# A change to a kernel

A Trainium2 kernel in raw Bass. Each change is traced through the code before it is run; then its result is given, and at the end why.

## The inputs

From the reference program:

~~~python
kernel_name = 'mk_early_fusion_d1_tok_img768_r4_623f56'
~~~

The reference program's inputs, by name, type and shape:

~~~text
x: float32 [32, 3, 112, 112]
txt: float32 [32, 32, 192]
L0_tok_pl_w: float32 [192, 3, 16, 16]
L0_tok_pl_b: float32 [192]
L0_tok_pl_dw: float32 [192, 1, 3, 3]
L0_tok_pl_pw: float32 [192, 192, 1, 1]
L0_tok_pl_pwb: float32 [192]
L0_tok_pg_w1: float32 [192, 768, 1, 1]
L0_tok_pg_b1: float32 [192]
L0_tok_pg_dw: float32 [192, 1, 3, 3]
L0_tok_pg_pw: float32 [192, 192, 1, 1]
L0_tok_pg_pwb: float32 [192]
L0_tok_pg_w2: float32 [192, 192, 1, 1]
L0_tok_pg_b2: float32 [192]
L0_tok_alpha: float32 [1, 192, 1, 1]
L0_tok_f1_dw: float32 [192, 1, 3, 3]
L0_tok_f1_pw: float32 [192, 192, 1, 1]
L0_tok_f1_pwb: float32 [192]
L0_tok_f2_dw: float32 [192, 1, 3, 3]
L0_tok_f2_pw: float32 [192, 192, 1, 1]
L0_tok_f2_pwb: float32 [192]
L0_tok_f3_dw: float32 [192, 1, 3, 3]
L0_tok_f3_pw: float32 [192, 192, 1, 1]
L0_tok_f3_pwb: float32 [192]
L0_tok_ln_g: float32 [192]
L0_tok_ln_b: float32 [192]
L0_tok_cls: float32 [1, 1, 192]
L0_attn_w_norm1: float32 [192]
L0_attn_W_in: float32 [384, 192]
L0_attn_W_gate: float32 [384, 192]
L0_attn_W_xproj: float32 [128, 384]
L0_attn_W_dt: float32 [384, 96]
L0_attn_b_dt: float32 [384]
L0_attn_A_log: float32 [384, 16]
L0_attn_D_skip: float32 [384]
L0_attn_W_out: float32 [192, 384]
L0_attn_w_ffn_norm: float32 [192]
L0_attn_W_up: float32 [512, 192]
L0_attn_W_gate_ffn: float32 [512, 192]
L0_attn_W_down: float32 [192, 512]
L0_ffn_ln1_g: float32 [192]
L0_ffn_ln1_b: float32 [192]
L0_ffn_in_proj_w: float32 [576, 192]
L0_ffn_in_proj_b: float32 [576]
L0_ffn_out_proj_w: float32 [192, 192]
L0_ffn_out_proj_b: float32 [192]
L0_ffn_ln2_g: float32 [192]
L0_ffn_ln2_b: float32 [192]
L0_ffn_router_w: float32 [8, 192]
L0_ffn_router_b: float32 [8]
L0_ffn_w1: float32 [8, 192, 768]
L0_ffn_b1: float32 [8, 768]
L0_ffn_w2: float32 [8, 768, 192]
L0_ffn_b2: float32 [8, 192]
~~~

## The kernel

This version passes the check below. Parts that the changes do not touch are left out, as marked.

~~~python
import itertools
from contextlib import ExitStack
import numpy as np
import concourse.bass as bass
from concourse import mybir
F32 = mybir.dt.float32
BF16 = mybir.dt.bfloat16
I32 = mybir.dt.int32
ALU = mybir.AluOpType
ACT = mybir.ActivationFunctionType
AX = mybir.AxisListType
B = 32
D = 192
HD = D // 2
# ... lines 15 to 17 left out
S = 1 + PATCHES + TXT
# ... lines 19 to 23 left out
    def __init__(self, eng, sem, base=0):
        self.eng, self.sem, self.base, self.n = eng, sem, base, 0
# ... lines 26 to 33 left out
def stack(base, *tensors):
    at = {}
    for name, size in tensors:
        at[name] = base
        base += -(-size // 32) * 32
    return at, base
# ... lines 40 to 42 left out
V_PL_PWB = 84
V_PG_PWB = 86
# ... lines 45 to 54 left out
V_B_DT = 108
# ... lines 56 to 59 left out
V_N = 121
CH = 4
# ... lines 62 to 69 left out
def tokenizer(nc, ctx, at, ps, H, vec, ident, eye, xcol, w_pl, w_pg, had, pw_mix, w96, vecs, pwb_row, lng_row, lnb_row, cls_row, txt):
    if True:
        def sb(name, shape, dt=F32):
            return nc.alloc_sbuf_tensor_at(name, shape, dt, offset=at[name])
        sems = []
        def sem(name):
            sems.append(ctx.enter_context(nc.semaphore(name)))
            return sems[-1]
# ... lines 78 to 252 left out
        def scalar(act, tail):
# ... lines 254 to 291 left out
            for w in range(WAVES):
# ... lines 293 to 305 left out
                if w < CH:
# ... lines 307 to 310 left out
                    for k in range(2):
                        act.activation(L2[:, k, w, :], psA[0:HD, k, 0:NP], ACT.Identity,
                                       bias=vec[0:HD, V_PL_PWB + k:V_PL_PWB + k + 1])
                        i = act.activation(LS[:, k, :], psA[0:HD, k, 0:NP], ACT.Identity,
                                           bias=gate[:, 6 + k:7 + k], scale=gate[:, 2 + k:3 + k])
                    i.then_inc(s_lev, 1)
                    act.wait_ge(s_g, w + 1)
                    for k in range(2):
                        i = act.activation(G2[:, k, :], psB[0:HD, k, 0:NP], ACT.Gelu,
                                           bias=vec[0:HD, V_PG_PWB + k:V_PG_PWB + k + 1])
                    i.then_inc(s_gev, 1)
                    act.wait_ge(s_w2, w + 1)
                    for k in range(2):
                        i = act.activation(TG[:, k, :], psA[0:HD, k, 0:NP], ACT.Identity,
                                           bias=gate[:, 4 + k:5 + k], scale=gate[:, k:k + 1])
# ... lines 326 to 334 left out
                if 0 <= w - 2 < CH:
# ... lines 336 to 339 left out
                    for k in range(2):
                        i = act.activation(R2[:, k, :], psA[0:HD, k, 0:NP], ACT.Relu,
                                           bias=vec[0:HD, V_F2_B + k:V_F2_B + k + 1])
                    i.then_inc(s_r2, 1)
        def vector(v, tail):
# ... lines 345 to 352 left out
            def take_rows(c):
                for n in range(c * IM // 2, (c + 1) * IM // 2):
                    v.wait_ge(s_f[2], n + 1)
                    v.tensor_tensor(T0[:, 2 * n:2 * n + 2, :], f3_bank[n % 3].rearrange("p (j c) -> p j c", j=2),
                                    rows[:, 0:1, :].broadcast_to([PATCHES, 2, D]), ALU.add).then_inc(s_t0, 1)
# ... lines 358 to 365 left out
            def norm_rows(c):
# ... lines 367 to 373 left out
                v.tensor_tensor(t, t, rows[:, 2:3, :].broadcast_to([PATCHES, IM, D]), ALU.add).then_inc(s_t1, 1)
# ... lines 375 to 409 left out
        def gpsimd(g, tail):
# ... lines 411 to 417 left out
            def add_up(k, w):
                n = tiles_before(w, k)
                out = DF[k][:, 1, 0:ROWS, :]
                for t in range(1, 9):
                    if t > 1:
                        g.wait_ge(s_sum, 8 * n + t - 1)
                    g.wait_ge(s_prod, 9 * n + t + 1)
                    a = prod[:, 9 * n % PRODUCTS] if t == 1 else out
                    g.tensor_tensor(out, a, prod[:, (9 * n + t) % PRODUCTS], ALU.add).then_inc(s_sum, 1)
# ... lines 427 to 456 left out
        tok = Stage()
        tok.sync, tok.tensor, tok.scalar, tok.vector, tok.gpsimd, tok.sems = sync, tensor, scalar, vector, gpsimd, sems
        tok.s_out, tok.s_cls, tok.s_t0, tok.s_lr, tok.s_sum, tok.s_dwf, tok.s_t1 = s_out, s_cls, s_t0, s_lr, s_sum, s_dwf, s_t1
        return tok
G = 4
N = G * S
ROUNDS = B // G
INNER = 384
NI = INNER // 128
STATE = 16
FFN = 512
NF = FFN // 128
EXPERTS = 8
TILES = B * S * 2 // 128 + EXPERTS - 1
RW = 208
CAP = -(-B * S // 128) * 128
BUCKET_ROWS = EXPERTS * CAP + 8 * 128
def at_least(eng, sem, value):
    if not isinstance(value, int) or value > 0:
        eng.wait_ge(sem, value)
HEADS = 12
DH = 16
DFF = 768
KF = DFF // 128
U32 = mybir.dt.uint32
GROUPS = ((0, 8), (8, 28), (28, 32))
def attention_front(nc, ctx, at, ps, H, vec, ident, w_qk, w_v, w_ao, w_r, rows_c, cst):
    def sb(name, shape, dt=F32):
        return nc.alloc_sbuf_tensor_at(name, shape, dt, offset=at[name])
    def sem(name):
        return ctx.enter_context(nc.semaphore(name))
# ... lines 488 to 495 left out
    s_w = sem("c_w"); s_cst = sem("c_cst"); s_qb = sem("c_qb"); s_x2 = sem("c_x2s"); s_tr = sem("c_tr"); s_x2T = sem("c_x2T")
# ... lines 497 to 499 left out
    def loads(sp):
        for dst, src in ((wqk, w_qk), (wv, w_v), (wao, w_ao), (wr, w_r), (cs, cst)):
            sp.dma_start(dst[:], src).then_inc(s_w, 16)
        sp.dma_start(bro[:], rows_c.rearrange("(a n) -> a n", a=1).broadcast_to([S, 2 * D + EXPERTS])).then_inc(s_w, 16)
    def fills(g):
        g.memset(nh[:], -0.5).then_inc(s_nh, 1)
        g.memset(V[:], 1.0).then_inc(s_cst, 1)
        g.memset(kB[:], 0.0).then_inc(s_cst, 1)
        g.memset(XS[:], 0.0).then_inc(s_cst, 1)
        g.memset(inc[:], 0.0).then_inc(s_cst, 1)
        g.wait_ge(s_nh, 1)
    def stats(v, own, n):
# ... lines 512 to 519 left out
        v.tensor_scalar(root[:, 1, a:b], mv[:, a:b, 1], 1.0 + 1e-5, 1e-5 * 1e-5, ALU.mult, ALU.add).then_inc(s_var, 1)
# ... lines 521 to 545 left out
    def scale_bias(act):
        act.activation(qb[:], vec[:, V_QB:V_QB + 3], ACT.Copy, scale=0.25).then_inc(s_qb, 1)
        act.wait_ge(s_qb, 1)
    def keep_rows(act, j, place):
        for k in range(2):
            act.wait_ge(s_tr, j * 2 + (k + 1))
            act.activation(x2T[:, k, :], ps[0:HD, place(f"RT{k}"), 0:N], ACT.Identity, bias=vec[0:HD, V_LN1_B + k:V_LN1_B + k + 1],
                           scale=vec[0:HD, V_LN1_G + k:V_LN1_G + k + 1]).then_inc(s_x2T, 1)
# ... lines 554 to 576 left out
    fr.s_w, fr.s_cst, fr.s_x2, fr.s_tr, fr.s_x2T, fr.s_q, fr.s_k, fr.s_qT, fr.s_kT, fr.s_v, fr.s_V, fr.s_r1 = (
        s_w, s_cst, s_x2, s_tr, s_x2T, s_q, s_k, s_qT, s_kT, s_v, s_V, s_r1)
    fr.loads, fr.fills, fr.stats, fr.roots, fr.rows_in, fr.turn, fr.project, fr.values = loads, fills, stats, roots, rows_in, turn, project, values
    fr.scale_bias, fr.keep_rows, fr.keep_queries, fr.keep_keys, fr.keep_values, fr.place = (
        scale_bias, keep_rows, keep_queries, keep_keys, keep_values, lambda name: BANKS[name])
    return fr
def mamba(nc, ctx, block, at, ps, tok, fr, H, vec, ident, w_zg, w_x, w_dt, a_log, w_o, w_ug, w_dn, onehot, b_d, xs):
    if True:
        def sb(name, shape, dt=F32):
# ... lines 586 to 591 stand in the diff
        wo = sb("wo", [128, NI, D]); wug = sb("wug", [HD, 2, 2, FFN]); wdn = sb("wdn", [128, NF, D])
        A = sb("A", [128, NI, STATE])
        oh = sb("oh", [HD, 2 * STATE]); sel = sb("sel", [HD, STATE, 128], BF16)
        zero = sb("b_zero", [128, RW])
        s_w = sem("b_w"); s_wA = sem("b_wA"); s_wo = sem("b_wo"); s_wug = sem("b_wug"); s_cst = sem("b_cst"); s_zero = sem("b_zs"); s_zf = sem("b_zf")
        s_own = sem("b_own"); s_left = sem("b_left"); s_var = sem("b_var"); s_root = sem("b_roots"); s_nh = sem("b_nhs"); nh = sb("b_nh", [S, 2, IM])
        RING = 4
        LONG = 4
# ... lines 600 to 607 stand in the diff
        y = sb("y", [128, NI * N]); x1 = sb("x1", [S, G, D]); hf = sb("hf", [S, G, D]); hfT = sb("hfT", [HD, 2, N])
        th = sb("th", [128, 2, N]); av = sb("av", [128, NF, N])
        ss = sb("b_ss", [S, G]); ms = sb("b_ms", [S, G]); rr = sb("b_rr", [S, G])
        SIDE, SIDE0, BANK_A, BANK_C, BANK_Y = 2, 6, 0, 2, 4
        HALF = NI * N // 2
        GROUP = 4
        s_A = sem("b_A"); s_A2 = sem("b_A2"); s_r1 = sem("b_r1s")
        s_hn = sem("b_hn"); s_tr = sem("b_tr"); s_hT = sem("b_hT"); s_gt = sem("b_gt"); s_zi = sem("b_zi")
        s_sg = sem("b_sg"); s_z = sem("b_z"); s_xp = [sem("b_xp0"), sem("b_xp1")]; s_dtin = sem("b_dtin"); s_hi = sem("b_hi")
# ... lines 617 to 623 stand in the diff
        def f2(t):
            return t.rearrange("p a b -> p (a b)")
        NONE = (None, 2, None, 0, 0)
        SIDE_TILES = [("O0", 0, s_x1, 2, 1), ("O1", 0, s_x1, 2, 2), ("RT0", 1, s_hT, 2, 1), ("RT1", 1, s_hT, 2, 2),
                      ("RG0", 1, s_z, 3, 1), ("RI0", 1, s_z, 3, 1), ("RG1", 1, s_z, 3, 2), ("RI1", 1, s_z, 3, 2),
                      ("RG2", 1, s_z, 3, 3), ("RI2", 1, s_z, 3, 3), ("X1", 1, s_R, 1, 1), ("X0", 1, s_dtin, 1, 1),
# ... lines 630 to 634 left out
        def bank(name):
            return SIDE0 + PLACE[name] % SIDE
        WIDE = {f"{w_}{m}": BANK_Y + (2 * m + k) % 4 for m in range(FFN // 128) for k, w_ in enumerate("GU")}
        WIDE.update(N0=BANK_Y, N1=BANK_Y + 1)
# ... lines 639 to 642 left out
        def program(engine, scan_first, step, pre, post, ending, side_first=False, done=(), late=lambda: None):
# ... lines 644 to 668 left out
        def _(sp):
            def tail(point):
                if point == "stages over":
                    for dst, src in ((wzg, w_zg), (wx, w_x), (wdt, w_dt), (oh, onehot)):
# ... lines 673 to 677 left out
            tok.sync(sp, tail)
            for j in range(ROUNDS):
                par = j % 2
                sp.wait_ge(s_Bs, j + 1)
                if j >= 2:
                    sp.wait_ge(s_bx, (j - 1) * STATE)
                sp.dma_start(b_d[par], Bs[:]).then_inc(s_bd, 16)
                sp.wait_ge(s_bd, 16 * (j + 1))
                for g in range(STATE // GROUP):
# ... lines 687 to 692 stand in the diff
                    sp.wait_ge(s_zero, 1)
                    sp.wait_ge(s_left, 4)
                    for s_ in tok.sems:
                        sp.sem_clear(s_)
                part = BUCKET_ROWS // ROUNDS
                sp.dma_start(xs[j * part:(j + 1) * part, :].rearrange("(n p) c -> p n c", p=128),
# ... lines 699 to 704 stand in the diff
            sp.wait_ge(s_zf, 16 * ROUNDS)
        @block.tensor
        def _(pe):
            def free(name, mine, other):
                n = PLACE[name]
                side = SIDE_TILES[n][1]
                for back in range(1, len(SIDE_TILES) // SIDE + 1):
                    k = n - SIDE * back
                    _, kind, s_free, per, at = SIDE_TILES[k]
                    index = mine if kind == side else other
                    if kind == 2 or index is None:
                        continue
                    if k < 0:
                        index = index - 1
                    if not isinstance(index, int) or index >= 0:
                        pe.wait_ge(s_free, index * per + at)
# ... lines 721 to 728 left out
            def step_size(name, m, j, other):
                free(name, j, other)
                pe.matmul(ps[:, bank(name), 0:N], wdt[:, m * 128:(m + 1) * 128], dtin[:], start=True, stop=True).then_inc(s_dtp, 1)
            def pre(j, par, s, other):
# ... lines 733 to 735 left out
                if s in (3, 4, 5):
                    m = s - 3
                    if m == 0:
                        pe.wait_ge(s_cst, 1)
# ... lines 740 to 760 left out
            def post(p, par, s, other):
                if s in (1, 2):
                    h = s - 1
                    if h == 0:
                        pe.wait_ge(s_y, p + 1)
# ... lines 766 to 788 left out
                if s in (14, 15):
# ... lines 790 to 793 left out
                        free(f"N{h}", p, other)
                    for q in range(2):
                        c = (2 * h + q) * S
                        for k in range(NF):
# ... lines 798 to 808 stand in the diff
                pe.sem_inc(s_left, 1)
                pe.wait_ge(s_cst, 3)
# ... lines 811 to 817 stand in the diff
                    mm = pe.matmul(ps[:, BANK_Y + h, 0:HALF], ident[:], f2(hs[:, s % LONG])[:, h * HALF:(h + 1) * HALF],
# ... lines 819 to 826 stand in the diff
                pe.wait_ge(s_wug, 16)
            EARLY = (2, 3, 4)
            def tail(point):
                for s in EARLY:
# ... lines 831 to 856 left out
            tok.tensor(pe, tail)
            program(pe, first, step, pre, post, ending, side_first=True, done=EARLY, late=late)
        @block.scalar
        def _(act):
# ... lines 861 to 871 stand in the diff
                    if isinstance(j, int) and j == 0:
                        act.wait_ge(s_r1, 1)
                    for q in range(G):
                        h_, b = rows_of(j, q)
                        a = act.activation(hn[:, q, :], h_, ACT.Identity, bias=nb12[:, b], scale=r12[:, b])
                    a.then_inc(s_hn, 1)
                if s == 2:
                    for k in range(2):
                        act.wait_ge(s_tr, j * 2 + (k + 1))
                        act.activation(hT[:, k, :], ps[0:HD, bank(f"RT{k}"), 0:N], ACT.Identity, bias=0.0,
                                       scale=vec[0:HD, V_NORM1 + k:V_NORM1 + k + 1]).then_inc(s_hT, 1)
                if s in (3, 4, 5):
                    m = s - 3
                    act.wait_ge(s_gt, j * 3 + (m + 1))
                    act.activation(sg[:, m, :], ps[:, bank(f"RG{m}"), 0:N], ACT.Tanh, scale=0.5).then_inc(s_sg, 1)
# ... lines 887 to 893 stand in the diff
                if s == 7:
                    act.wait_ge(s_R, j + 1)
# ... lines 896 to 905 stand in the diff
                    act.wait_ge(s_u, j + 1)
                    act.activation(f2(ax[:]), f2(u[:]), ACT.Copy, bias=1.0).then_inc(s_w1, 1)
                    act.wait_ge(s_w1, j * 2 + 1)
                    act.activation(f2(ax[:]), f2(ax[:]), ACT.Copy, bias=-1.0).then_inc(s_w1, 1)
                if s == 11:
                    act.activation(f2(lnw[:]), f2(u[:]), ACT.Ln, bias=1.0).then_inc(s_c1, 1)
                if s == 14:
                    if other is not None:
                        act.wait_ge(s_x1, other * 2 + 2)
                    for q in range(G):
                        h_, b = rows_of(j, q)
                        act.activation(xl[:, par, q, :], h_, ACT.Identity, bias=nb1[:, b], scale=r1[:, b]).then_inc(s_xl, 1)
            def post(p, par, s, other):
                if s in (3, 4):
# ... lines 920 to 923 left out
                    if h == 1:
                        act.wait_ge(s_sq, p * G + G)
                        act.activation(ms[:], ss[:], ACT.Copy, bias=1e-6, scale=1.0 / D).then_inc(s_ms, 1)
# ... lines 927 to 931 left out
                if s == 7:
                    for k in range(2):
                        act.wait_ge(s_tr2, p * 2 + (k + 1))
                        act.activation(hfT[:, k, :], ps[0:HD, bank(f"PT{k}"), 0:N], ACT.Identity, bias=0.0,
                                       scale=vec[0:HD, V_FFN_NORM + k:V_FFN_NORM + k + 1]).then_inc(s_hfT, 1)
# ... lines 937 to 940 left out
            def decays(i, par, t):
                for h, parts in ((0, ((0, 0, G, 0), (1, 0, G // 2, N))), (1, ((1, G // 2, G, 0), (2, 0, G, N // 2)))):
# ... lines 943 to 950 left out
                    a.then_inc(s_ab, 1)
            def first():
                act.sem_inc(s_left, 1)
                act.wait_ge(s_A2, 1)
                act.activation(f2(A[:]), f2(A[:]), ACT.Exp).then_inc(s_A, 1)
                act.wait_ge(s_A, 1)
                act.activation(f2(A[:]), f2(A[:]), ACT.Copy, scale=-1.0).then_inc(s_A, 1)
                act.wait_ge(s_A, 2)
                act.wait_ge(s_cst, 3)
# ... lines 960 to 968 left out
            def ending(last):
# ... lines 970 to 977 left out
                act.wait_ge(fr.s_cst, 4)
# ... lines 979 to 987 left out
        def _(v):
# ... lines 989 to 991 left out
            def chunk_stats(c):
                a = slice(c * IM, (c + 1) * IM)
                v.wait_ge(tok.s_out[c], 16)
# ... lines 995 to 1002 left out
                own.did(v.tensor_scalar(negm[:, a], mv[:, a, 0], -1.0, None, ALU.mult))
                own.need(own.n)
                v.sem_inc(s_var, 1)
            def pre(j, par, s, other):
                if s in (3, 4, 5):
# ... lines 1008 to 1010 left out
                    v.scalar_tensor_tensor(z[:, par, m * N:(m + 1) * N], sg[:, m, :], 1.0, ps[:, bank(f"RI{m}"), 0:N],
                                           ALU.add, ALU.mult).then_inc(s_z, 1)
                if s == 6:
                    x_ = ps[:, bank("X1"), 0:N]
                    v.wait_ge(s_hi, j + 1)
                    v.tensor_tensor(R[:], x_[0:64], P3[0:64, par, :], ALU.subtract).then_inc(s_R, 1)
                if s == 10 and isinstance(j, int) and j == 0:
# ... lines 1018 to 1027 stand in the diff
            def drain(p, par):
                v.wait_ge(s_ys, p * STATE + STATE)
                for h, m, a, b in ((0, 0, 0, N), (0, 1, N, HALF), (1, 1, HALF, 2 * N), (1, 2, 2 * N, 3 * N)):
                    n = v.scalar_tensor_tensor(y[:, a:b], z[:, par, a:b], vec[:, V_DSKIP + m:V_DSKIP + m + 1],
                                               ps[:, BANK_Y + h, a - h * HALF:b - h * HALF], ALU.mult, ALU.add)
                n.then_inc(s_y, 1)
            def post(p, par, s, other):
                if s in (1, 2):
# ... lines 1036 to 1039 left out
                    v.tensor_tensor(x1[:, 2 * h:2 * h + 2, :], xl[:, par, 2 * h:2 * h + 2, :],
                                    ps[0:S, bank(f"O{h}"), 0:2 * D].rearrange("p (j c) -> p j c", j=2), ALU.add).then_inc(s_x1, 1)
                if s in (10, 11, 12, 13):
                    m = s - 10
                    v.wait_ge(s_th, p * 4 + (m + 1))
                    v.scalar_tensor_tensor(th[:, m % 2, :], th[:, m % 2, :], 1.0, ps[:, wide(f"G{m}", p), 0:N], ALU.add, ALU.mult).then_inc(s_tv, 1)
                    v.wait_ge(s_tv, p * 4 + (m + 1))
                    v.wait_ge(s_up, p * 4 + (m + 1))
                    v.scalar_tensor_tensor(av[:, m, :], th[:, m % 2, :], 0.5, ps[:, wide(f"U{m}", p), 0:N], ALU.mult, ALU.mult).then_inc(s_av, 1)
# ... lines 1049 to 1055 left out
            def scan(i, t):
                for h in range(2):
                    v.wait_ge(s_ab, 2 * (i * STATE + t) + (h + 1))
                    if h == 0:
                        v.wait_ge(s_bx, i * STATE + (t + 1))
                        at_least(v, s_ys, i * STATE + (t - LONG + 1))
                    c = slice(h * HALF, (h + 1) * HALF)
                    v.tensor_tensor_scan(f2(hs[:, t % LONG])[:, c], ps[:, BANK_A + h, 0:HALF], f2(Bx[:, t % RING])[:, c],
                                         0.0, ALU.mult, ALU.add).then_inc(s_scan, 1)
            def first():
# ... lines 1066 to 1076 stand in the diff
                    scan(i, s + 1)
            def tail(point):
                if point == "last but one taps":
                    v.wait_ge(tok.s_cls, 32)
                    chunk_stats(0)
                    v.wait_ge(s_w, 64)
                    v.tensor_scalar(wzg[:, :, 0, :], wzg[:, :, 0, :], 0.5, None, ALU.mult).then_inc(s_cst, 1)
                    v.tensor_copy(sel[:], oh[:, STATE:2 * STATE].rearrange("p (s a) -> p s a", a=1).broadcast_to([HD, STATE, 128])).then_inc(s_cst, 1)
                if point == "last wave":
                    v.wait_ge(tok.s_lr, CH)
# ... lines 1087 to 1089 left out
                if point == "last rows":
                    v.wait_ge(tok.s_t0, CH * IM // 2)
                    v.memset(ps[:, BANK_A:BANK_A + 2, :], 0.0).then_inc(s_cst, 1)
# ... lines 1093 to 1097 left out
            v.tensor_scalar(f2(A[:]), f2(A[:]), 80.0, None, ALU.min).then_inc(s_A2, 1)
            for c in range(1, CH):
                chunk_stats(c)
            def ending(last):
# ... lines 1102 to 1109 left out
                v.wait_ge(s_H, 2 * ROUNDS)
# ... lines 1111 to 1119 left out
                v.wait_ge(s_H, 2 * ROUNDS + 2)
                fr.stats(v, own, 2)
                v.wait_ge(fr.s_w, 16 * 6)
                v.wait_ge(fr.s_cst, 4)
# ... lines 1124 to 1126 left out
        def _(g):
            def chunk_roots(c):
# ... lines 1129 to 1132 left out
                g.tensor_tensor(nb[:, :, a], root[:, :, a], negm[:, a].rearrange("p (a b) -> p a b", a=1).broadcast_to([S, 2, IM]),
                                ALU.mult).then_inc(s_r1, 1)
            def pre(j, par, s, other):
                if s == 7:
                    g.wait_ge(s_mid, j + 1)
                    g.tensor_tensor(P3[0:32, par, :], R[0:32, :], Pm[:], ALU.subtract).then_inc(s_P3, 1)
                if s in (10, 11) and isinstance(j, int) and j == 0:
                    return
                if s == 10:
# ... lines 1142 to 1148 stand in the diff
                    g.tensor_tensor(f2(dt[:, par]), f2(ax[:]), f2(lnw[:]), ALU.add).then_inc(s_dt, 1)
                    g.wait_ge(s_dt, j + 1)
                    g.tensor_tensor(f2(dtz[:, par]), f2(dt[:, par]), z[:, par, :], ALU.mult).then_inc(s_dtz, 1)
            def post(p, par, s, other):
                if s == 4:
# ... lines 1154 to 1161 left out
            def inputs(i, par, t):
                if t % GROUP == 0:
                    g.wait_ge(s_Bb[t % STATE // GROUP], (i + t // STATE + 1) * 16)
                at_least(g, s_scan, 2 * (i * STATE + (t - RING + 1)))
# ... lines 1166 to 1168 left out
                g.tensor_tensor(Bx[:, t % RING], dtz[:, p],
                                Bb[:, p, t % STATE, :].rearrange("p (a n) -> p a n", a=1).broadcast_to([128, NI, N]),
                                ALU.mult).then_inc(s_bx, 1)
            def first():
                g.wait_ge(tok.s_dwf[2], CH)
# ... lines 1174 to 1180 stand in the diff
                chunk_roots(0)
            g.memset(nh[:], -0.5).then_inc(s_nh, 1)
            g.wait_ge(s_nh, 1)
            tok.gpsimd(g, tail)
            for c in range(1, CH):
                chunk_roots(c)
            g.memset(zero[:], 0.0).then_inc(s_zero, 1)
            def ending(last):
                g.wait_ge(s_bx, ROUNDS * STATE)
# ... lines 1190 to 1200 left out
def attention(nc, ctx, block, at, ps, fr, left, H, out, xs, W1, W2, te, to, ident, vec, w1d, w2d):
    if True:
        def sb(name, shape, dt=F32):
            return nc.alloc_sbuf_tensor_at(name, shape, dt, offset=at[name])
        def sem(name):
            return ctx.enter_context(nc.semaphore(name))
        mv, r1, r12, nh, wqk, wv, wao, wr, bro, cs = fr.mv, fr.r1, fr.r12, fr.nh, fr.wqk, fr.wv, fr.wao, fr.wr, fr.bro, fr.cs
        kB, V, XS, inc, turned, x2, x2T, qT = fr.kB, fr.V, fr.XS, fr.inc, fr.turned, fr.x2, fr.x2T, fr.qT
        s_w, s_cst, s_x2, s_tr, s_x2T, s_q, s_k, s_qT, s_kT, s_v, s_V, s_r1 = (
# ... lines 1210 to 1234 left out
        SIDE_TILES = [("RT0", FRONT, s_x2T, 2, 1), ("RT1", FRONT, s_x2T, 2, 2), ("NT0", NEWS, s_xnT, 2, 1), ("NT1", NEWS, s_xnT, 2, 2),
# ... lines 1236 to 1239 left out
        def bank(name):
            return SIDE0 + PLACE[name] % 2
# ... lines 1242 to 1248 left out
        def program(engine, step, front, norm=lambda p, par, q: None, route=lambda i, par, q: None, early=lambda i, par, q: None):
# ... lines 1250 to 1261 left out
        def _(sp):
            sp.wait_ge(left.s_H, 2 * ROUNDS + 2)
# ... lines 1264 to 1271 left out
            sp.wait_ge(s_H0, 16 * ROUNDS)
        @block.tensor
        def _(pe):
            pe.wait_ge(s_cst, 4)
            pe.wait_ge(s_V, 2)
            pe.wait_ge(left.s_H, 2 * ROUNDS + 2)
# ... lines 1278 to 1385 left out
        def _(act):
# ... lines 1387 to 1394 left out
            def route(i, par, q):
                if q == 0 and is_round(i - 2):
                    for k in range(2):
                        act.wait_ge(s_nt, (i - 2) * 2 + (k + 1))
                        act.activation(xnT[:, k, :], ps[0:HD, bank(f"NT{k}"), 0:N], ACT.Identity,
                                       bias=vec[0:HD, V_LN2_B + k:V_LN2_B + k + 1],
                                       scale=vec[0:HD, V_LN2_G + k:V_LN2_G + k + 1]).then_inc(s_xnT, 1)
# ... lines 1402 to 1607 left out
def experts(nc, at, out, W1, W2, te, to, ident, vec, xs, b2d):
    with ExitStack() as ctx:
        def sb(name, shape, dt=F32):
            return nc.alloc_sbuf_tensor_at(name, shape, dt, offset=at[name])
        def sem(name):
            return ctx.enter_context(nc.semaphore(name))
        xg = sb("xg", [128, 2, RW]); xT = sb("xT", [HD + 1, 2, 2, 128]); hb = sb("hb", [128, 2, DFF])
        hT = sb("hT_", [128, 2, KF, 128]); yb = sb("yb", [128, 2, D]); yt = sb("yt", [128, 2, D]); b2 = sb("b2", [128, EXPERTS, D])
        tail = sb("tail", [128, 4, EXPERTS + 1]); dest = sb("dest", [128, 2], U32)
        ps = ctx.enter_context(nc.psum_tensor("e_ps", [128, 8, BANK], F32))
        s_xg = [sem("e_xg0"), sem("e_xg1")]; s_b2 = sem("e_b2")
        s_cst = sem("e_cst"); s_tx = sem("e_tx"); s_xT = sem("e_xT"); s_h = sem("e_h"); s_ge = sem("e_ge"); s_cp = sem("e_cp")
# ... lines 1620 to 1651 left out
        def _(pe):
            pe.wait_ge(s_cst, 1)
# ... lines 1654 to 1678 left out
            def down(j, p, e, between):
# ... lines 1680 to 1686 left out
                mm.then_inc(s_y, 1)
# ... lines 1688 to 1707 left out
        def _(act):
            act.dma_start(b2[:], b2d.rearrange("(a e) d -> a e d", a=1).broadcast_to([128, EXPERTS, D])).then_inc(s_b2, 16)
            act.wait_ge(s_cst, 1)
            def affine(j, p):
                act.wait_ge(s_tx, j + 1)
                for k in range(2):
                    a = act.activation(xT[0:HD, p, k, :], ps[0:HD, 0, k * 128:(k + 1) * 128], ACT.Identity,
                                       bias=vec[0:HD, V_LN2_B + k:V_LN2_B + k + 1], scale=vec[0:HD, V_LN2_G + k:V_LN2_G + k + 1])
# ... lines 1716 to 1730 left out
        def _(v):
            v.memset(xT[HD:HD + 1], 1.0).then_inc(s_cst, 1)
# ... lines 1733 to 1739 left out
            def step(j, p4):
                p = p4 % 2
                e_out = expert(j - 1) if is_tile(j - 1) else None
                if is_tile(j):
                    v.wait_ge(s_ht, j + 1)
                    v.tensor_copy(hT[:, p].rearrange("p (a k) n -> p a (k n)", a=2), ps[:, 5:7, 0:384]).then_inc(s_hT, 1)
# ... lines 1746 to 1749 left out
                if is_tile(j - 1):
                    t = (p4 + 3) % 4
                    v.wait_ge(s_y, j)
# ... lines 1753 to 1758 left out
                    v.tensor_scalar(yt[:, 1 - p, :], yb[:, 1 - p, :], tail[:, t, bass.ds(e_out, 1)], None, ALU.mult).then_inc(s_yt, 1)
# ... lines 1760 to 1799 left out
def _layout(x):
# ... lines 1801 to 1844 left out
    before = np.triu(np.ones((s, s), f32), 1)
    keep = np.ones((8, 5), f32)
    keep[:, 0] = 0
    wide = lambda v: np.broadcast_to(v.reshape(1, -1), (s, v.size))
# ... lines 1849 to 1852 left out
def places(base):
    F, NS = 4, 3 * N * 4
    shared, base = stack(-(-base // 32) * 32, ("vec", V_N * F), ("b_id", 128 * F), ("te", (TILES + 1) * F),
                         ("to", (TILES + 1) * F))
    pad, half = (CH * PADC + 2 * EDGE) * F, NP * 2 * F
    dense = 2 * IM * ROW * GRID * F
    early, over = stack(base, ("wp", 6 * D * F), ("hd", 2 * PIX * F), ("wc", KT * 2 * D * F), ("pwm", 3 * D * F), ("xc", 2 * KT * NP * F),
                        ("D1", 3 * IM * ROW * GRID * F), ("LS", half), ("G2", half), ("TG", half), ("PF0", 2 * pad), ("PF1", 2 * pad))
# ... lines 1861 to 1870 stand in the diff
    more, top = stack(late["L2"], ("z", 2 * NS), ("P3", 2 * N * 2), ("Pm", N * 2), ("A", NI * STATE * F), ("wo", NI * D * F), ("wdn", NF * D * F))
    assert top <= late["prod"]
    rest, top = stack(late["prod"], ("dt", 2 * NS), ("dtz", 2 * NS), ("xl", 2 * G * D * F))
    assert top <= late["DF0"]
    states, top = stack(top, ("hs", 4 * NS))
    assert top <= late["rows"]
    post, top = stack(top, ("y", NS), ("x1", G * D * F), ("hf", G * D * F), ("hfT", 2 * N * F), ("th", 2 * N * F), ("av", NF * N * F),
                      ("wug", 4 * FFN * F), ("b_zero", RW * F), ("b_ss", G * F), ("b_ms", G * F), ("b_rr", G * F))
    assert top <= end
    stats, _ = stack(end, ("b_st", IM * 6 * F), ("b_mv", B * 2 * F), ("b_root", 2 * B * F), ("b_nb", 2 * B * F), ("b_negm", B * F),
                     ("b_nh", 2 * IM * F))
    small = G * F
    table = G * EXPERTS * F
    front, top = stack(base, ("wqk", 12 * 128 * F), ("wv", 2 * D * F), ("wao", 2 * D * F), ("wr", 2 * EXPERTS * F),
# ... lines 1885 to 1888 left out
    routing, top = stack(top, ("c_x", 2 * D * F), ("ao", 2 * D * F), ("aoT", 4 * S * F), ("XN", 2 * G * D * F),
                         *((name, table) for name in ("c_L", "c_eq", "c_t", "c_l2", "c_sel0", "c_sel1", "c_gt0", "c_gt1", "c_sl")),
                         *((name, small) for name in ("c_ms", "c_rr", "c_m0", "c_m1", "c_it", "c_d", "c_e2", "c_gs0", "c_gs1")),
                         ("c_st", G * 6 * F), ("c_mg", G * 2 * F), ("c_sf", 2 * G * F), ("c_slot", 4 * G * F), ("c_ni", EXPERTS * F),
                         ("c_nt", EXPERTS * F), ("c_ct", EXPERTS * F), ("c_hop", EXPERTS * F), ("c_tf", (TILES + 1) * F),
                         ("mx", 2 * HEADS * F), ("rc", 2 * HEADS * F), ("Mx", EXPERTS * (G + 1) * F))
    top = max(top, first["Bb"])
    heads, top = stack(top, ("c_inc", EXPERTS * (G + 1) * F), ("kB", 24 * N * F), ("XS", 2 * G * RW * F))
    assert top <= scan["Bx"]
    heads2, top = stack(top, ("E", 2 * HEADS * S * F), ("PT", 2 * HEADS * S * F))
    w_experts, end = stack(top, ("W1", 2 * EXPERTS * DFF * F), ("W2", KF * EXPERTS * D * F))
    tiles, top = stack(base, ("xg", 2 * RW * F), ("xT", 4 * 128 * F), ("hb", 2 * DFF * F), ("hT_", 2 * KF * 128 * F), ("yb", 2 * D * F),
                       ("yt", 2 * D * F), ("b2", EXPERTS * D * F), ("tail", 4 * (EXPERTS + 1) * F), ("dest", 2 * F))
    assert top <= w_experts["W1"]
    at = {}
    for part in (shared, early, late, first, scan, more, rest, states, post, stats, front, routing, heads, heads2, w_experts, tiles):
        at.update(part)
# ... lines 1906 to 1912 stand in the diff
            at = places(nc.sbuf_base)
            vec = nc.alloc_sbuf_tensor_at("vec", [128, V_N], F32, offset=at["vec"])
            ident = nc.alloc_sbuf_tensor_at("b_id", [128, 128], F32, offset=at["b_id"])
            tok = tokenizer(nc, tok_ctx, at, ps, H, vec, ident, io["eye"], io["xcol"], io["w_pl"], io["w_pg"], io["had"], io["pw_mix"],
                            io["w96"], io["vecs"], io["pwb_row"], io["lng_row"], io["lnb_row"], io["cls_row"], io["txt"])
            fr = attention_front(nc, ctx, at, ps, H, vec, ident, io["w_qk"], io["w_v"], io["w_ao"], io["w_r"], io["rows_c"], io["cst"])
            block = ctx.enter_context(nc.Block())
            left = mamba(nc, ctx, block, at, ps, tok, fr, H, vec, ident, io["w_zg"], io["w_x"], io["w_dt"], io["a_log"], io["w_o"],
                         io["w_ug"], io["w_dn"], io["onehot"], b_d, xs)
# ... lines 1922 to 1925 left out
            to = nc.alloc_sbuf_tensor_at("to", [1, TILES + 1], I32, offset=at["to"])
            attention(nc, ctx, block, at, ps, fr, left, H, io["out"], xs, W1, W2, te, to, ident, vec, io["w1d"], io["w2d"])
        experts(nc, at, io["out"], W1, W2, te, to, ident, vec, xs, io["b2d"])
def kernel(**inputs):
# ... lines 1930 to 1933 left out
    io = {name: nc.dram_tensor(f"in_{name}", a.shape, mybir.dt.from_np(a.dtype), kind="ExternalInput").ap()
          for name, a in arrays.items()}
    io["out"] = nc.dram_tensor("out_0", (128 + B * S, D), F32, kind="ExternalOutput").ap()
# ... lines 1937 to 1939 left out
~~~

## The check

Each version is built for the chip and then run in the instruction-level simulator with its race detector on. The run must end, and the outputs must be finite and agree with the reference within bounds. A version can fail by a data race, a semaphore race, a deadlock, NaN or inf, wrong values, a read of memory that it has not written, or a refusal by the build. The simulator fills memory that was never written with NaN and refuses most reads of bytes that still belong to an earlier tile.

## Change 1, to the kernel above

~~~diff
--- before.py
+++ after.py
@@ -586,6 +586,9 @@
             return nc.alloc_sbuf_tensor_at(name, shape, dt, offset=at[name])
         def sem(name):
             return ctx.enter_context(nc.semaphore(name))
+        POOLED = (1, 3, 5)
+        SPREAD = [s for s in range(STATE) if s not in POOLED]
+        NP_, NS_ = len(POOLED), len(SPREAD)
         mv = sb("b_mv", [S, B, 2]); root = sb("b_root", [S, 2, B]); nb = sb("b_nb", [S, 2, B]); negm = sb("b_negm", [S, B])
         st = sb("b_st", [S, IM, 6]); r1, r12, nb1, nb12 = root[:, 0, :], root[:, 1, :], nb[:, 0, :], nb[:, 1, :]
         wzg = sb("wzg", [HD, 2, 2, INNER]); wx = sb("wx", [128, NI, 192]); wdt = sb("wdt", [HD, INNER])
@@ -600,8 +603,8 @@
         AHEAD = 3
         xl = sb("xl", [S, 2, G, D]); hn = sb("hn", [S, G, D]); hT = sb("hT", [HD, 2, N])
         sg = sb("sg", [128, NI, N]); z = sb("z", [128, 2, NI * N]); dtin = sb("dtin", [HD, N])
-        P3 = sb("P3", [HD, 2, N], BF16); Pm = sb("Pm", [32, N], BF16); R = sb("R", [64, N]); Bs = sb("Bs", [STATE, N])
-        rl = sb("rl", [128, NI, N]); ax = sb("ax", [128, NI, N]); u = sb("u", [128, NI, N]); lnw = sb("lnw", [128, NI, N])
+        P3 = sb("P3", [HD, 2, N], BF16); Pm = sb("Pm", [32, N], BF16); R = sb("R", [64, N]); Bs = sb("Bs", [2 * STATE, N])
+        Cb = sb("Cb", [128, len(POOLED), N]); ax = sb("ax", [128, NI, N]); u = sb("u", [128, NI, N]); lnw = sb("lnw", [128, NI, N])
         dt = sb("dt", [128, 2, NI, N]); dtz = sb("dtz", [128, 2, NI, N])
         Bb = sb("Bb", [128, 2, STATE, N]); Bx = sb("Bx", [128, RING, NI, N])
         hs = sb("hs", [128, LONG, NI, N])
@@ -617,7 +620,7 @@
         s_Bs = sem("b_Bs"); s_bd = sem("b_bd"); s_Bb = [sem(f"b_Bb{g}") for g in range(STATE // GROUP)]
         s_R = sem("b_Rs"); s_mid = sem("b_mid"); s_P3 = sem("b_P3"); s_dtp = sem("b_dtp"); s_xd = sem("b_xd"); s_u = sem("b_u")
         s_w1 = sem("b_w1"); s_c1 = sem("b_c1"); s_sp = sem("b_sp"); s_dt = sem("b_dt"); s_dtz = sem("b_dtz"); s_pc = sem("b_pc")
-        s_ab = sem("b_ab"); s_bx = sem("b_bx"); s_scan = sem("b_scan"); s_hc = sem("b_hc"); s_ys = sem("b_ys"); s_y = sem("b_y")
+        s_ab = sem("b_ab"); s_bx = sem("b_bx"); s_scan = sem("b_scan"); s_hc = sem("b_hc"); s_hp = sem("b_hp"); s_Cb = sem("b_Cb"); s_ys = sem("b_ys"); s_y = sem("b_y")
         s_o = sem("b_o"); s_x1 = sem("b_x1"); s_sq = sem("b_sqs"); s_ms = sem("b_mss"); s_rr = sem("b_rr2"); s_hf = sem("b_hf"); s_tr2 = sem("b_tr2")
         s_hfT = sem("b_hfT"); s_g = sem("b_g"); s_up = sem("b_up"); s_th = sem("b_th"); s_tv = sem("b_tv"); s_av = sem("b_av"); s_dn = sem("b_dn")
         s_H = sem("b_H"); s_xl = sem("b_xl"); s_add = sem("b_add")
@@ -687,6 +690,11 @@
                     rows = slice(g * GROUP, (g + 1) * GROUP)
                     sp.dma_start(Bb[:, par, rows, :],
                                  b_d[par, rows, :].rearrange("(a s) n -> a s n", a=1).broadcast_to([128, GROUP, N])).then_inc(s_Bb[g], 16)
+                sp.wait_ge(s_cst, 2)
+                if j > 0:
+                    sp.wait_ge(s_hp, j * NP_)
+                sp.dma_start(Cb[:], b_d[par, STATE + POOLED[0]:STATE + POOLED[-1] + 1:2, :].rearrange("(a s) n -> a s n", a=1)
+                             .broadcast_to([128, NP_, N])).then_inc(s_Cb, 16)
                 if j == 0:
                     sp.wait_ge(tok.s_out[CH - 1], 16)
                     sp.dma_start(wug[:], w_ug).then_inc(s_wug, 16)
@@ -699,6 +707,8 @@
                              zero[:].rearrange("p (a c) -> p a c", a=1).broadcast_to([128, part // 128, RW])).then_inc(s_zf, 16)
             sp.wait_ge(s_dt, ROUNDS)
             sp.wait_ge(s_P3, ROUNDS)
+            sp.wait_ge(s_Cb, 16 * ROUNDS)
+            sp.wait_ge(s_hp, NP_ * ROUNDS)
             fr.loads(sp)
             for g in range(STATE // GROUP):
                 sp.wait_ge(s_Bb[g], 16 * ROUNDS)
@@ -798,11 +808,11 @@
                             mm = pe.matmul(ps[0:S, wide(f"N{h}", p), q * D:(q + 1) * D], av[:, k, c:c + S], wdn[:, k, :],
                                            start=k == 0, stop=k == NF - 1)
                     mm.then_inc(s_dn, 1)
-            def spread_c(i, par, t):
-                at_least(pe, s_hc, i * STATE + t - 1)
-                if t % STATE == 0:
-                    pe.wait_ge(s_P3, i + t // STATE + 1)
-                pe.matmul(ps[:, BANK_C + t % 2, 0:N], sel[:, t % STATE, :], P3[:, (par + t // STATE) % 2, :],
+            def spread_c(i, par, n):
+                at_least(pe, s_hc, i * NS_ + n - 1)
+                if n % NS_ == 0:
+                    pe.wait_ge(s_P3, i + n // NS_ + 1)
+                pe.matmul(ps[:, BANK_C + (par * NS_ + n) % 2, 0:N], sel[:, SPREAD[n % NS_], :], P3[:, (par + n // NS_) % 2, :],
                           start=True, stop=True).then_inc(s_pc, 1)
             def first():
                 pe.wait_ge(tok.s_t0, CH * IM // 2)
@@ -811,7 +821,10 @@
                 spread_c(0, 0, 0)
                 spread_c(0, 0, 1)
             def add_y(i, s):
-                pe.wait_ge(s_hc, i * STATE + (s + 1))
+                if s in POOLED:
+                    pe.wait_ge(s_hp, i * NP_ + POOLED.index(s) + 1)
+                else:
+                    pe.wait_ge(s_hc, i * NS_ + SPREAD.index(s) + 1)
                 if s == 0:
                     at_least(pe, s_y, i)
                 for h in range(2):
@@ -819,8 +832,13 @@
                                    start=s == 0, stop=s == STATE - 1)
                 mm.then_inc(s_ys, 1)
             def step(i, par, s, last):
-                if not last or s + 2 < STATE:
-                    spread_c(i, par, s + 2)
+                if s in POOLED:
+                    return
+                n = SPREAD.index(s)
+                if not last or n + 2 < NS_:
+                    spread_c(i, par, n + 2)
+                if s - 1 in POOLED:
+                    add_y(i, s - 1)
                 add_y(i, s)
             def late():
                 pe.wait_ge(s_wo, 32)
@@ -861,11 +879,11 @@
             def rows_of(j, q):
                 b = bass.ds(j * G + q, 1)
                 return H[:, b, :].rearrange("p a c -> p (a c)"), b
-            def softplus_in(j, m):
+            def softplus_in(j, par, m):
                 if isinstance(j, int) and j == 0 and m == 0:
-                    act.wait_ge(s_cst, 2)
+                    act.wait_ge(tok.s_sum, 8 * 3 * CH)
                 act.wait_ge(s_dtp, j * 3 + (m + 1))
-                act.activation(rl[:, m, :], ps[:, bank(f"D{m}"), 0:N], ACT.Relu, bias=vec[:, V_B_DT + m:V_B_DT + m + 1])
+                act.activation(dt[:, par, m, :], ps[:, bank(f"D{m}"), 0:N], ACT.Relu, bias=vec[:, V_B_DT + m:V_B_DT + m + 1])
                 act.activation(ax[:, m, :], ps[:, bank(f"D{m}"), 0:N], ACT.Abs, bias=vec[:, V_B_DT + m:V_B_DT + m + 1]).then_inc(s_xd, 1)
             def pre(j, par, s, other):
                 if s == 0:
@@ -887,7 +905,7 @@
                 if s == 6:
                     act.wait_ge(s_xp[1], j + 1)
                     at_least(act, s_bd, j * 16)
-                    act.activation(Bs[:], ps[0:STATE, bank("X1"), 0:N], ACT.Copy).then_inc(s_Bs, 1)
+                    act.activation(Bs[:], ps[0:2 * STATE, bank("X1"), 0:N], ACT.Copy).then_inc(s_Bs, 1)
                     act.activation(P3[:, par, :], ps[0:HD, bank("X1"), 0:N], ACT.Copy).then_inc(s_hi, 1)
                     act.wait_ge(s_xp[0], j + 1)
                     act.activation(dtin[:], ps[0:HD, bank("X0"), 0:N], ACT.Copy).then_inc(s_dtin, 1)
@@ -896,10 +914,10 @@
                     act.activation(P3[32:64, par, :], R[32:64, :], ACT.Copy)
                     act.activation(Pm[:], R[0:32, :], ACT.Copy).then_inc(s_mid, 1)
                 if s == 8:
-                    softplus_in(j, 0)
-                    softplus_in(j, 1)
+                    softplus_in(j, par, 0)
+                    softplus_in(j, par, 1)
                 if s == 9:
-                    softplus_in(j, 2)
+                    softplus_in(j, par, 2)
                     act.wait_ge(s_xd, j * 3 + 3)
                     act.activation(f2(u[:]), f2(ax[:]), ACT.Exp, scale=-1.0).then_inc(s_u, 1)
                 if s == 10:
@@ -1018,10 +1036,9 @@
                     v.wait_ge(s_w1, 2)
                     v.tensor_tensor(f2(ax[:]), f2(u[:]), f2(ax[:]), ALU.subtract).then_inc(s_sp, 1)
                     v.wait_ge(s_sp, 1)
-                    v.tensor_tensor(f2(ax[:]), f2(ax[:]), f2(rl[:]), ALU.add).then_inc(s_sp, 1)
+                    v.tensor_tensor(f2(ax[:]), f2(ax[:]), f2(dt[:, par]), ALU.add).then_inc(s_sp, 1)
                     v.wait_ge(s_sp, 2)
                     v.wait_ge(s_c1, 1)
-                    v.wait_ge(tok.s_sum, 8 * 3 * CH)
                     v.tensor_tensor(f2(dt[:, par]), f2(ax[:]), f2(lnw[:]), ALU.add).then_inc(s_dt, 1)
                     v.wait_ge(s_dt, 1)
                     v.tensor_tensor(f2(dtz[:, par]), f2(dt[:, par]), z[:, par, :], ALU.mult).then_inc(s_dtz, 1)
@@ -1066,11 +1083,13 @@
                 v.sem_inc(s_left, 1)
                 scan(0, 0)
             def step(i, par, s, last):
-                v.wait_ge(s_scan, 2 * (i * STATE + s) + 2)
-                v.wait_ge(s_pc, i * STATE + (s + 1))
-                v.tensor_tensor(hs[:, s % LONG], hs[:, s % LONG],
-                                ps[:, BANK_C + s % 2, 0:N].rearrange("p (a n) -> p a n", a=1).broadcast_to([128, NI, N]),
-                                ALU.mult).then_inc(s_hc, 1)
+                if s not in POOLED:
+                    n = SPREAD.index(s)
+                    v.wait_ge(s_scan, 2 * (i * STATE + s) + 2)
+                    v.wait_ge(s_pc, i * NS_ + (n + 1))
+                    v.tensor_tensor(hs[:, s % LONG], hs[:, s % LONG],
+                                    ps[:, BANK_C + (par * NS_ + n) % 2, 0:N].rearrange("p (a n) -> p a n", a=1).broadcast_to([128, NI, N]),
+                                    ALU.mult).then_inc(s_hc, 1)
                 if s == 0 and (not isinstance(i, int) or i > 0):
                     drain(i - 1, 1 - par)
                 if not last or s + 1 < STATE:
@@ -1142,7 +1161,7 @@
                     g.wait_ge(s_w1, j * 2 + 2)
                     g.tensor_tensor(f2(ax[:]), f2(u[:]), f2(ax[:]), ALU.subtract).then_inc(s_sp, 1)
                     g.wait_ge(s_sp, j * 2 + 1)
-                    g.tensor_tensor(f2(ax[:]), f2(ax[:]), f2(rl[:]), ALU.add).then_inc(s_sp, 1)
+                    g.tensor_tensor(f2(ax[:]), f2(ax[:]), f2(dt[:, par]), ALU.add).then_inc(s_sp, 1)
                 if s == 11:
                     g.wait_ge(s_c1, j + 1)
                     g.wait_ge(s_sp, j * 2 + 2)
@@ -1174,7 +1193,16 @@
                 g.sem_inc(s_left, 1)
                 for t in range(AHEAD):
                     inputs(0, 0, t)
+            def times_c(i, s):
+                c = POOLED.index(s)
+                if c == 0:
+                    g.wait_ge(s_Cb, i * 16 + 16)
+                g.wait_ge(s_scan, 2 * (i * STATE + s) + 2)
+                g.tensor_tensor(hs[:, s % LONG], hs[:, s % LONG],
+                                Cb[:, c, :].rearrange("p (a n) -> p a n", a=1).broadcast_to([128, NI, N]), ALU.mult).then_inc(s_hp, 1)
             def step(i, par, s, last):
+                if s in POOLED:
+                    times_c(i, s)
                 if not last or s + AHEAD < STATE:
                     inputs(i, par, s + AHEAD)
             def tail(point):
@@ -1861,10 +1889,10 @@
     late, end = stack(over, ("PF2", 2 * pad), ("L2", CH * half), ("R2", half), ("prod", PRODUCTS * ROWS * GRID * F), ("DF0", dense),
                       ("DF1", dense), ("DF2", dense), ("wf", 8 * D * F), ("rows", 3 * D * F), ("gate", 8 * F), ("st", IM * 6 * F),
                       ("mv", B * 2 * F), ("ve", B * F), ("rs", B * F), ("nh", B * F), ("P1", 3 * pad))
-    first, top = stack(base, ("rl", NS), ("ax", NS), ("u", NS), ("lnw", NS), ("hn", G * D * F), ("hT", 2 * N * F), ("sg", NS),
+    first, top = stack(base, ("Cb", NS), ("ax", NS), ("u", NS), ("lnw", NS), ("hn", G * D * F), ("hT", 2 * N * F), ("sg", NS),
                        ("dtin", N * F), ("R", N * F), ("Bs", N * F), ("wzg", 4 * INNER * F), ("wx", NI * 192 * F), ("wdt", INNER * F),
                        ("sel", STATE * 128 * 2), ("Bb", 2 * STATE * N * F))
-    first["oh"] = first["rl"]
+    first["oh"] = first["Cb"]
     assert top <= late["L2"] and first["Bb"] < early["PF0"]
     scan, top = stack(top, ("Bx", 4 * NS))
     assert top <= late["L2"]
@@ -1906,7 +1934,7 @@
     return at
 def program(nc, io):
     xs = nc.dram_tensor("buckets", (BUCKET_ROWS, RW), F32, kind="Internal").ap()
-    b_d = nc.dram_tensor("b_rows", (2, STATE, N), F32, kind="Internal").ap()
+    b_d = nc.dram_tensor("b_rows", (2, 2 * STATE, N), F32, kind="Internal").ap()
     with nc.sbuf_tensor("H", [S, B, D], F32) as H:
         with ExitStack() as ctx, ExitStack() as tok_ctx:
             ps = ctx.enter_context(nc.psum_tensor("ps", [128, 8, BANK], F32))
~~~

### Trace

1. The hunks in order.
 - Hunk 1: constants `POOLED = (1, 3, 5)`, `SPREAD` (13 states), `NP_ = 3`, `NS_ = 13`.
 - Hunk 2: `Bs` grows to 32 partitions; `rl` goes and `Cb` [128, 3, N] comes.
 - Hunk 3: new semaphores `s_hp`, `s_Cb`.
 - Hunk 4: SP loads three C rows of `b_d` into `Cb` every round.
 - Hunk 5: two more waits before `fr.loads`.
 - Hunks 6 and 7: PE counts spreads by `n`, and adds pooled states one step late.
 - Hunks 8 to 10: ACT writes the Relu into `dt[:, par]`, waits on `tok.s_sum` instead of `s_cst`, and copies 32 rows into `Bs`.
 - Hunks 11 and 13: the softplus sum reads `dt[:, par]`; Vector loses its `s_sum` wait.
 - Hunk 12: Vector skips the C product for pooled states.
 - Hunk 14: `times_c` on Pool.
 - Hunks 15 and 16: `Cb` takes the place of `rl`, `oh` aliases it, and `b_d` has 32 rows per parity.

2. C rows. `sel` is copied from `oh[:, STATE:2 * STATE]`, so C is carried in rows 16 to 31 of the 32-row group. `STATE + POOLED[0]:STATE + POOLED[-1] + 1:2` is 17:22:2, which is rows 17, 19 and 21: states 1, 3, 5. The shape [3, N] broadcasts to [128, 3, N], equal to `Cb[:]`. `Bs` takes `ps[0:2 * STATE, ...]`; the neighbouring copy already reads `ps[0:HD, bank("X1")]`, so those rows are written. The [32, N] DMA fits `b_d[par]`.

3. Is `b_d[par]` overwritten while `Cb` is being loaded from it? Round j=2 rewrites `b_d[0]`, last read by the `Cb` DMA of round 0. SP passed `sp.wait_ge(s_hp, 3)` in round 1. `s_hp` 3 comes after Pool's `g.wait_ge(s_Cb, 16)`, so that load had landed. In general the wait in round j-1 covers round j-2. The read of `b_d` follows `sp.wait_ge(s_bd, 16 * (j + 1))`, the completion wait which the Trainium skill's DMA page asks for.

4. Is `Cb` overwritten while in use? Round j loads after `s_hp >= 3j`, so all three products of round j-1 are complete. Pool waits `s_Cb >= 16i + 16` at c=0; one DMA is in flight at a time, so no other increment can satisfy that value. The total is 128, which the SP wait `16 * ROUNDS` matches.

5. The memory under `Cb`. `oh` shares its start. Vector reads `oh` into `sel` with the second `s_cst` increment, and SP waits `s_cst >= 2` before the load. The two increments come in order from Vector. The size stays NS = 12N bytes; HALF = 1.5N must fit 512 words, so N <= 341 and NS <= 4092 bytes. Early `wp` is 6·192·4 = 4608 bytes at the same base, so only `wp` and `oh` lie there. SP loaded `oh` there at "stages over", and the new load follows on the same SP after `s_Bs`. The exact wait at "stages over" is left out. At the other end `wqk` is 6144 bytes at base and covers `Cb`; `fr.loads` now waits `s_hp >= 24` and `s_Cb >= 128`.

6. Relu in `dt`. Does ACT write over a live `dt[par]`? In pre of round j the scan is i = j-1 and decays read `dt[1 - par]`. Decays of round j-2 are earlier ACT instructions; Vector's scans waited `s_ab` for them, and ACT learns of that through Vector's `s_hc`, on which PE waits, and PE's `s_dtp`, on which ACT waits before the Relu. Pool's `dtz` read of round j-2 (for j = 2 it is Vector's) precedes Pool's `s_dt` for round j-1, and the decays for j-1 need that result before round j is prepared. Their wait line is left out. Readers of the Relu come after `s_w1`, which ACT raises after the Relu. Pool then writes the sum to `dt` after `s_sp >= 2j + 2`, raised by the instruction that read the Relu. The in-place reuse is ordered.

7. Tokenizer alias of `dt`. `rest` begins at `late["prod"]`. ACT waits `tok.s_sum >= 96` at j=0, m=0. There are 12 tiles of 8 additions, so 96 is the final count; Pool reached it only after `s_prod` for every product, and the additions are the shown reads. Vector lost its wait, but its `dt` and `dtz` writes follow `s_w1 >= 2` and `s_c1 >= 1`, which ACT raises after its own `s_sum` wait. Order is carried through.

8. Could SP clear `s_sum` before ACT's wait? The clear needs `s_left >= 4`. ACT increments `s_left` in `first`, the routine for the start of the scan. The body of `program` is left out, but the scan needs `dt`, which needs ACT's round-0 softplus. That puts pre(0) first. Can the wait hang? PE's D tiles are outside `EARLY = (2, 3, 4)`, so they follow `tok.tensor`, and Pool's tokenizer work does not depend on them.

9. The removed `s_cst >= 2` on ACT protected `rl` over `oh`; `dt` is elsewhere. `ax` begins NS bytes above `oh`, whose row is 128 bytes. PE's `pe.wait_ge(s_cst, 1)` behind the wzg scaling already puts `s_dtp` after Vector's `s_w >= 64`.

10. Spread banks. Global index is 13i + n; its parity equals (13·par + n) mod 2, the expression used on both PE and Vector. PE's `first` issues n=0 and n=1. At s=0 n=2 waits `s_hc >= 1`; s=2 (n=1) issues n=3 and waits `s_hc >= 2`; s=15 (n=12) issues n=14, next round's n=1, in P3's other half, after n=13 waited `s_P3`. Bank n-2 is always consumed first. `s_pc` and `s_hc` count 13 a round, matching Vector's `i * NS_ + (n + 1)`. In the last round n+2 < 13 stops at 12.

11. Y order. PE adds 0, then at s=2 adds 1 and 2, at s=4 adds 3 and 4, at s=6 adds 5 and 6, then 7 to 15. `start` falls on 0 and `stop` on 15, and `s_ys` gains 16, so `drain`'s wait stands.

12. Deadlock from the late additions? Vector's scan t waits `s_ys >= 16i + t - 3`. Scan 5 (Vector step 4) needs state 1, added at PE step 2, which needs hc of states 0 and 2 (Vector steps 0 and 2) and `s_hp` from Pool step 1, which needs scan 1. Scan 7 (step 6) needs state 3 at PE step 4; scan 9 (step 8) needs state 5 at PE step 6. PE's side work in step 6 needs at most Vector's side work of step 6. No cycle closes. Pool step s waits scan s-1, and scan s where it runs `times_c`, then makes Bx for s+3; scan s+1 needs Bx s+1, made at step s-2 or in `first`. SP's wait on `s_hp` 3j is met at state 5, before `s_Bs` j+1 even arrives at step 6 of pre.

13. The slots of `hs`. `times_c` writes slot s%4 after both half scans. PE reads after `s_hp`, and Vector reuses the slot only after `s_ys`. Vector's scans have initial value 0.0 and do not read another state's slot. Pool touches only SBUF operands, in fp32, with each core on its own partitions, so the Trainium skill's GPSIMD warning about partitions written by another core does not apply.

14. Weighing. No fault was found. The riskiest accesses are the `Cb` load over the old `oh`, closed by `sp.wait_ge(s_cst, 2)` and then `sp.wait_ge(s_hp, j * NP_)`, and the early Relu write over `prod`, closed by `act.wait_ge(tok.s_sum, 8 * 3 * CH)`. What remains uncertain lies in left-out lines, chiefly the order within `program` and the waits in the decays. The forecast is a pass.

Verdict before the run: it passes the check (chance of passing: 86 in 100).

### Result

The version passed the check. It also gave the right result on a Trainium2 chip.

## Why change 1 passed

A near version failed with a data race:

~~~text
RaceCondition: Single-core race (core 0)
WRITE(wqk_82) without proper synchronization with prior op WRITE(Cb_123) that updates b_Cb to 128, but this WRITE only waited on b_Cb >= 112. Both are SDMA packets (numbered per (queue, engine) ring, over the whole run, in the order their producers registered them): prior is packets on HWDGE queue of SP (qSPDynamicHW) engines 0,1,2,3,4,5,6,7,8,9,10,11,12,13,14,15 (#76 on engine 0); current is packets on HWDGE queue of SP (qSPDynamicHW) engines 0,1,2,3,4,5,6,7,8,9,10,11,12,13,14,15 (#78 on engine 0): the two DMAs spray these bytes over their engines differently (or the simulator does not know w [cut]
[cut]
~~~

From that version to this one:

~~~diff
--- before.py
+++ after.py
@@ -708,8 +708,9 @@
             sp.wait_ge(s_dt, ROUNDS)
             sp.wait_ge(s_P3, ROUNDS)
+            sp.wait_ge(s_Cb, 16 * ROUNDS)
+            sp.wait_ge(s_hp, NP_ * ROUNDS)
             fr.loads(sp)
             for g in range(STATE // GROUP):
                 sp.wait_ge(s_Bb[g], 16 * ROUNDS)
-            sp.wait_ge(s_Cb, 16 * ROUNDS)
             sp.wait_ge(s_zf, 16 * ROUNDS)
         @block.tensor
~~~

The easiest place to break is the end of the SP stream. `Cb` and `wqk` both start at `base`, and `fr.loads(sp)` begins with the DMA into `wqk`, over the bytes that the eighth `Cb` load fills.

Round 7's loop waits `s_hp` at 21, which Pool can reach only after `s_Cb` is 112, the seventh load. Nothing in the loop covers the eighth, whose full count is 16 * 8 = 128.

The near version ran `fr.loads(sp)` first and waited `s_Cb` for 128 afterwards. Its message says exactly this: the `wqk` write follows `WRITE(Cb_123)` that updates `b_Cb` to 128 but "only waited on b_Cb >= 112". Both DMAs are on SP's queue. The Trainium skill's DMA page says that completion is not FIFO per issuing engine, and that only the full completion count shows the data landed. That rule decides the case.

This version waits `s_Cb` at `16 * ROUNDS` before `fr.loads(sp)`. It also waits `s_hp` at 3 * 8 = 24, so Pool's last reads of `Cb` are done. The message, as far as it is printed, does not name those reads against the `wqk` write. No run of a version with only the `s_Cb` wait moved is shown.

The trace in hindsight. The forecast was right. Step 5 decided it: it names `wqk` over `Cb` and the waits for 24 and 128. Step 14 ranks the load over `oh` and the `prod` alias above it; the near run broke at `wqk`.

False: step 1, "Hunks 15 and 16: `Cb` takes the place of `rl`"; the diff has 17 hunks, PE takes 6 to 8, and these are 16 and 17; every number in that list after PE's is one too low. Step 5's "only `wp` and `oh` lie there" holds for the earlier bytes alone: `wqk`, which the step itself names later, and `xg` start at `base` too.

Steps 6 and 8 rest on left-out lines (the decay wait, the body of `program`). Step 12's "before `s_Bs` j+1 even arrives" is a guess. The pass settles these doubts for the simulator, and the chip run gave the right result.

To carry over. When a new buffer is refilled by DMA every round and a later DMA on the same queue reuses its bytes, check that the final load's full count and the last reader's count are awaited before the reuse, since the loop's own waits stop one round short.
